# A change to a kernel

A Trainium2 kernel in raw Bass. Each change is traced through the code before it is run; then its result is given, and at the end why.

## The kernel

This version passes the check below. Parts that the changes do not touch are left out, as marked.

~~~python
from contextlib import ExitStack
import numpy as np
import concourse.bass as bass
from concourse import mybir
FP32 = mybir.dt.float32
BF16 = mybir.dt.bfloat16
I32 = mybir.dt.int32
ALU = mybir.AluOpType
ACT = mybir.ActivationFunctionType
AX = mybir.AxisListType
P = 128
def build(nc, x, adj, eps, W1, b1, rms_w, W2, b2, Wg, bg, F1, fb1, F2, fb2, out):
    B, N, D = x.shape
    H = W1.shape[1]
    E = Wg.shape[0]
    TOK = B * N
    NT = TOK // P
    TPB = N // P
    GT = 4
    GTOK = GT * P
    NG = NT // GT
    GPB = TPB // GT
    assert GPB == 2
    HC = H // P
    TILE = 256
    J = TILE // P
    NTILE = (2 * TOK + E * (TILE - 1)) // TILE
    MAXT = TOK // TILE
    R = TOK + TILE
    SPARE = NTILE - 2 * TOK // TILE
    ROW = D + 1
    NOWHERE = 1.0e6
    CW1, CB1, CW2, CB2 = 0, H, H + HC, H + HC + H
    WROW = CB2 + D
    BIG = 3.0e38
    slots = nc.dram_tensor("slots", [E * R + SPARE * TILE, ROW], FP32, kind="Internal").ap()
    pairs_out = nc.dram_tensor("pairs_out", [2 * TOK, D], FP32, kind="Internal").ap()
    ctx = ExitStack()
    with ctx:
        def sb(name, shape, dt=FP32):
            return ctx.enter_context(nc.sbuf_tensor(name, shape, dt))
        def sem(name):
            return ctx.enter_context(nc.semaphore(name))
        x_all = sb("x_all", [P, NT, D])
        adj_in = [sb(f"adj_in{i}", [P, GT, N]) for i in range(2)]
# ... lines 46 to 51 left out
        rows = [sb(f"rows{i}", [P, 2, GT, ROW]) for i in range(2)]
        xn2T = sb("xn2T", [P, GTOK])
        weights = sb("weights", [P, E, WROW])
# ... lines 55 to 60 left out
        NS = HC + E * HC + E
# ... lines 62 to 64 left out
        ident = sb("ident", [P, P])
# ... lines 66 to 69 left out
        ln_eps = sb("ln_eps", [P, TPB])
        rms_eps = sb("rms_eps", [P, TPB])
        falling = sb("falling", [P, GT, E])
        place_id = sb("place_id", [P, 2, NT])
        pad_rows = sb("pad_rows", [P, J, ROW])
        ss = sb("ss", [P, GT])
        rms_var = sb("rms_var", [P, GT])
# ... lines 77 to 86 left out
        top = sb("top", [P, 2, GT])
# ... lines 88 to 92 left out
        base = sb("base", [P, E])
        base0 = sb("base0", [P, E])
        place = sb("place", [P, GT, E])
        picked = sb("picked", [P, 2, GT, E])
        dest = [sb(f"dest{i}", [P, 2, GT], I32) for i in range(2)]
        gap = sb("gap", [P, NT])
        prob = sb("prob", [P, 2, NT])
        step_k = sb("step_k", [1, E, MAXT])
        t_cnt = sb("t_cnt", [1, E])
        t_gt = sb("t_gt", [1, E, MAXT])
# ... lines 103 to 113 left out
        tail = sb("tail", [1, E], I32)
        slot = [sb(f"slot{i}", [P, J, ROW]) for i in range(4)]
        xeT = [sb(f"xeT{i}", [P, TILE]) for i in range(2)]
        hT = [sb(f"hT{i}", [P, HC, TILE]) for i in range(2)]
        ye = [sb(f"ye{i}", [P, J, D]) for i in range(4)]
        goes = [sb(f"goes{i}", [P, J], I32) for i in range(4)]
        F1raw = adj_in[0][:, :, :].rearrange("p a n -> p (a n)").rearrange("p (c d) -> p c d", d=D)
        F2raw = adj_in[1][:, :, :].rearrange("p a n -> p (a n)").rearrange("p (e h) -> p e h", h=H)
        flat = [a[:, :, :].rearrange("p a n -> p (a n)") for a in adj_in]
        wcur = [flat[i // 2][:, (i % 2) * WROW:(i % 2 + 1) * WROW] for i in range(4)]
        Yin = [adj_in[i][:, 0:2, :].rearrange("p k (t d) -> p k t d", d=D) for i in range(2)]
        def bank(name):
            return ctx.enter_context(nc.psum_tensor(name, [P, 512], FP32))
        ps_t = [bank(f"ps_t{i}") for i in range(2)]
# ... lines 128 to 134 left out
        s_adj = [sem(f"adj_in_sem{i}") for i in range(2)]
        s_const = sem("const_in")
        s_eps = sem("eps_in")
        s_F1 = sem("F1_in")
        s_F2 = sem("F2_in")
# ... lines 140 to 147 left out
        s_evA = sem("adjT_even_ready")
        s_evD = sem("adjT_odd_ready")
# ... lines 150 to 160 left out
        s_x1 = sem("x1_ready")
# ... lines 162 to 167 left out
        s_row2 = sem("rows_second_ready")
# ... lines 169 to 173 left out
        s_base = sem("base_updated")
        s_dest = sem("dest_ready")
        s_scat = [sem(f"rows_scattered{i}") for i in range(2)]
        s_dve = sem("dve_order")
        s_act = sem("act_order")
        s_pool = sem("pool_order")
        s_turn = sem("pool_turns")
        s_turn_dve = sem("dve_turns")
        s_spare = sem("spare_rows_filled")
        s_tails = sem("tails_filled")
        s_table = sem("table_ready")
        s_wT = sem("weights_transposed")
        s_wTa = sem("weights_copied_act")
        s_wTd = sem("weights_copied_dve")
        s_fb1c = sem("fb1_copied")
        s_slot = [sem(f"slot_in{i}") for i in range(4)]
# ... lines 190 to 192 left out
        s_goes = sem("goes_ready")
# ... lines 194 to 196 left out
        s_l2 = sem("layer2_done")
        s_ye = sem("ye_ready")
        s_ysc = [sem(f"results_scattered{i}") for i in range(4)]
        s_exp = sem("exp_ready")
        s_yin = [sem(f"results_in{i}") for i in range(2)]
        s_out = sem("out_ready")
        s_stored = sem("out_stored")
        adj_g = adj.rearrange("b (h t p) m -> (b h) p t m", h=GPB, p=P)
        x_t = x.rearrange("b (t p) d -> p (b t) d", p=P)
        out_t = out.rearrange("b (t p) d -> p (b t) d", p=P)
        y_t = pairs_out.rearrange("(k t p) d -> p k t d", k=2, p=P)
        def wait(eng, s, v):
            if not (isinstance(v, int) and v <= 0):
                eng.wait_ge(s, v)
        class Order:
            def __init__(self, eng, s, links):
                self.eng, self.s, self.links, self.base, self.k = eng, s, links, 0, 0
            def step(self, base):
                self.base, self.k = base, 0
            def link(self, ins):
                self.k += 1
                ins.then_inc(self.s, 1)
                self.eng.wait_ge(self.s, self.base + self.k)
            def end(self):
                assert self.k <= self.links, self.k
                if self.k < self.links:
                    self.eng.sem_inc(self.s, self.links - self.k)
        def first_part(eng, step, last):
            def peeled(g):
                step(g, g % 2, g // 2)
            for g in range(4):
                peeled(g)
            with eng.Fori(2, B - 1) as b:
                for par in range(2):
                    step(b * 2 + par, par, b)
            for g in range(NG - 2, last + 1):
                peeled(g)
        def has(g, lag):
            return not isinstance(g, int) or 0 <= g - lag < NG
        LOOPED = (NTILE - 4) // 4
        def second_part(eng, step, lag):
            for t in range(4):
                step(t, t)
            with eng.Fori(1, 1 + LOOPED) as i:
                for k in range(4):
                    step(i * 4 + k, k)
            for t in range(4 + 4 * LOOPED, NTILE + lag):
                step(t, t % 4)
        def live(t, lag):
            return not isinstance(t, int) or 0 <= t - lag < NTILE
        def turn(t, k, n):
            return (t - k % n) // n if isinstance(t, int) else None
        block = ctx.enter_context(nc.Block())
        @block.sync
        def _(sp):
            sp.dma_start(epss[:, :], eps.to_broadcast([P, 1])).then_inc(s_eps, 16)
            sp.dma_start(x_all[:, 0:TPB, :], x_t[:, 0:TPB, :]).then_inc(s_x0, 16)
            sp.dma_start(adj_in[0][:, :, :], adj_g[0]).then_inc(s_adj[0], 16)
            sp.dma_start(adj_in[1][:, :, :], adj_g[1]).then_inc(s_adj[1], 16)
            sp.wait_ge(s_const, 16 * 9)
            sp.dma_start(x_all[:, TPB:NT, :], x_t[:, TPB:NT, :]).then_inc(s_xr, 16)
            with sp.Fori(1, B) as b:
                for par in range(2):
                    sp.wait_ge(s_tp, b * (2 * TPB) + (par - 1) * TPB)
                    sp.dma_start(adj_in[par][:, :, :],
                                 adj_g[bass.ds(b * 2 + par, 1)].rearrange("o p t m -> (o p) t m")
                                 ).then_inc(s_adj[par], 16)
            sp.wait_ge(s_tp, TPB * (NG - 1))
            sp.dma_start(F1raw, F1.rearrange("e (c p) d -> p (e c) d", p=P)).then_inc(s_F1, 16)
            sp.wait_ge(s_tp, TPB * NG)
            sp.dma_start(F2raw, F2.rearrange("e d h -> d e h")).then_inc(s_F2, 16)
            sp.wait_ge(s_table, 1)
            for e in range(E):
                row = sp.value_load(tail[0:1, e:e + 1], min_val=e * R, max_val=e * R + TOK)
                sp.dma_start(slots[bass.ds(row, TILE), :].rearrange("(p j) c -> p j c", j=J),
                             pad_rows[:, :, :]).then_inc(s_tails, 16)
            sp.wait_ge(s_tails, 16 * E)
            sp.wait_ge(s_spare, 16 * SPARE)
            sp.wait_ge(s_scat[0], 16 * GT * NG)
            sp.wait_ge(s_scat[1], 16 * GT * NG)
            sp.wait_ge(s_wTa, E)
            sp.wait_ge(s_wTd, E)
            sp.wait_ge(s_fb1c, 1)
            sp.wait_ge(s_fb2, 16)
            def load(t, k):
                expert = sp.value_load(table[0:1, 0, bass.ds(t, 1)], min_val=0, max_val=E - 1)
                first = sp.value_load(table[0:1, 1, bass.ds(t, 1)], min_val=0,
                                      max_val=E * R + (SPARE - 1) * TILE)
                wait(sp, s_eT, t - 3)
                wait(sp, s_goes, t - 3)
                sp.dma_start(slot[k][:, :, :], slots[bass.ds(first, TILE), :]
                             .rearrange("(p j) c -> p j c", j=J)).then_inc(s_slot[k], 16)
                wait(sp, s_l2, t - 3)
                wait(sp, s_ye, t - 3)
                sp.dma_start(wcur[k],
                             weights[:, bass.ds(expert, 1), :].rearrange("p o w -> p (o w)")
                             ).then_inc(s_wcur[k], 16)
            second_part(sp, load, 0)
            for b in range(B):
                if b == 0:
                    for k in range(4):
                        n = (NTILE + 3 - k) // 4
                        sp.wait_ge(s_ysc[k], 16 * J * n)
                if b >= 2:
                    sp.wait_ge(s_out, b - 1)
                for c in range(2):
                    sp.dma_start(Yin[b % 2][:, c, :, :], y_t[:, c, b * TPB:(b + 1) * TPB, :]).then_inc(s_yin[b % 2], 16)
        @block.tensor
        def _(pe):
            pe.wait_ge(s_ident, 1)
            def step(g, par, b):
                def T(m):
                    if m == 0:
                        pe.wait_ge(s_epsadd, 4 * g + 4)
# ... lines 311 to 345 left out
                    for j in range(GT):
                        ins = pe.transpose(ps_x[:, j * P:(j + 1) * P], rows[par][:, 0, j, 0:D], ident[:, :])
                    ins.then_inc(s_xT, 1)
                tm(4)
                if has(g, 2):
                    q = g - 2
                    pe.wait_ge(s_xTc, q + 1)
# ... lines 353 to 389 left out
                            ins = pe.matmul(ps_y[:, j * P:(j + 1) * P], siluT[:, c, j * P:(j + 1) * P],
                                            W2s[:, c, :], start=(c == 0), stop=(c == HC - 1))
                    ins.then_inc(s_y, 1)
                if has(g, 0):
                    M(TPB - 1)
                if isinstance(g, int) and g == 0:
                    pe.wait_ge(s_const, 16 * 9)
                    pe.transpose(ps_g[:, 0:NS], small[:, :], ident[0:NS, 0:NS]).then_inc(s_smallT, 1)
            first_part(pe, step, NG + 1)
            pe.wait_ge(s_F1, 16)
            pe.wait_ge(s_F2, 16)
            for e in range(E):
                if e == 0:
                    pe.wait_ge(s_evA, 4 * NG)
                    pe.wait_ge(s_evD, 4 * NG)
                wait(pe, s_wTa, e)
                for c in range(HC):
                    ins = pe.transpose(ps_t[0][:, c * P:(c + 1) * P], F1raw[:, e * HC + c, :], ident[:, :])
                ins.then_inc(s_wT, 1)
                wait(pe, s_wTd, e)
                for c in range(HC):
                    ins = pe.transpose(ps_t[1][:, c * P:(c + 1) * P], F2raw[:, e, c * P:(c + 1) * P], ident[:, :])
                ins.then_inc(s_wT, 1)
            ps_e = [ps_t[0], ps_t[1]]
            ps_1 = [ps_agg, ps_h[0], ps_h[1], ps_x]
            ps_2 = [ps_y, ps_g]
            def tile(t, k):
                if live(t, 0):
                    pe.wait_ge(s_slot[k], 16 * (t // 4 + 1) if isinstance(t, int) else t * 4 + (16 - 4 * k))
                    wait(pe, s_eTc, t - 1)
                    for j in range(J):
                        ins = pe.transpose(ps_e[k % 2][:, j * P:(j + 1) * P], slot[k][:, j, 0:D], ident[:, :])
                    ins.then_inc(s_eT, 1)
                if live(t, 1):
                    u, ku = t - 1, (k - 1) % 4
                    pe.wait_ge(s_eTc, u + 1)
                    pe.wait_ge(s_wcur[ku],
                               16 * (u // 4 + 1) if isinstance(u, int) else u * 4 + (16 - 4 * ku))
                    for c in range(HC):
                        wait(pe, s_reluD if c % 2 else s_reluA, 2 * (u - 1) + c // 2 + 1)
                        pe.matmul(ps_1[c][:, 0:TILE], wcur[ku][:, CW1 + c * P:CW1 + (c + 1) * P],
                                  xeT[ku % 2][:, :], start=True, stop=True).then_inc(s_l1, 1)
                if live(t, 2):
                    u, ku = t - 2, (k - 2) % 4
                    pe.wait_ge(s_reluA, 2 * u + 2)
                    pe.wait_ge(s_reluD, 2 * u + 2)
                    wait(pe, s_ye, u - 1)
                    for j in range(J):
                        for c in range(HC):
                            ins = pe.matmul(ps_2[ku % 2][:, j * P:(j + 1) * P], hT[ku % 2][:, c, j * P:(j + 1) * P],
                                            wcur[ku][:, CW2 + c * D:CW2 + (c + 1) * D],
                                            start=(c == 0), stop=(c == HC - 1))
                    ins.then_inc(s_l2, 1)
            second_part(pe, tile, 2)
        @block.scalar
        def _(act):
# ... lines 446 to 453 left out
            act.dma_start(W2s[:, 0:2, :], W2[0:H // 2, :].rearrange("(c p) d -> p c d", p=P)).then_inc(s_const, 16)
            act.dma_start(W2s[:, 2:4, :], W2[H // 2:H, :].rearrange("(c p) d -> p c d", p=P)).then_inc(s_const, 16)
            act.dma_start(weights[:, :, CB2:CB2 + D], fb2[None, :, :].to_broadcast([P, E, D])).then_inc(s_fb2, 16)
            def step(g, par, b):
                def evac(m):
                    if has(g, 0):
                        act.wait_ge(s_tp, TPB * g + m + 1)
                        wait(act, s_mm, TPB * g + m - 3)
                        act.activation(adjT[:, m % 4, :], ps_t[m % 2][:, :], ACT.Copy).then_inc(s_evA, 1)
# ... lines 463 to 476 left out
                    act.activation(xn2T[:, :], ps_x[:, :], ACT.Copy).then_inc(s_xTc, 1)
                    act.wait_ge(s_row1, q + 1)
                    act.activation(rows[par][:, 1, :, 0:D], rows[par][:, 0, :, 0:D], ACT.Copy).then_inc(s_row2, 1)
                evac(4)
                if isinstance(g, int) and g == 1:
                    act.wait_ge(s_smallc, 1)
                    act.activation(weights[:, :, CB1:CB1 + HC], fb1T.rearrange("p (e c) -> p e c", c=HC),
# ... lines 484 to 488 left out
                        act.wait_ge(s_hT, 4 * q + c + 1)
                        act.activation(siluT[:, c, :], ps_h[c % 2][:, :], ACT.Silu,
                                       scale=rmsT[:, c:c + 1]).then_inc(s_silu, 1)
                evac(6)
            first_part(act, step, NG + 1)
            for e in range(E):
                act.wait_ge(s_wT, 2 * e + 1)
                act.activation(weights[:, e, CW1:CW1 + H], ps_t[0][:, :], ACT.Copy).then_inc(s_wTa, 1)
            ps_1 = [ps_agg, ps_h[0], ps_h[1], ps_x]
            def tile(t, k):
                if live(t, 1):
                    u, ku = t - 1, (k - 1) % 4
                    for c in (0, 2):
                        act.wait_ge(s_l1, 4 * u + c + 1)
                        wait(act, s_l2, u - 1)
                        act.activation(hT[ku % 2][:, c, :], ps_1[c][:, 0:TILE], ACT.Relu,
                                       bias=wcur[ku][:, CB1 + c:CB1 + c + 1]).then_inc(s_reluA, 1)
            second_part(act, tile, 1)
            act.wait_ge(s_base, NG)
            act.activation(prob[:, 1, :], gap[:, :], ACT.Exp).then_inc(s_exp, 1)
            for b in range(B):
                act.wait_ge(s_out, b + 1)
                act.dma_start(out_t[:, b * TPB:(b + 1) * TPB, :],
                              x_all[:, b * TPB:(b + 1) * TPB, :]).then_inc(s_stored, 16)
            act.wait_ge(s_stored, 16 * B)
        @block.gpsimd
        def _(pool):
            order = Order(pool, s_pool, 4)
# ... lines 517 to 525 left out
                               pattern=[[-1, P]], channel_multiplier=1).then_inc(s_ident, 1)
            pool.affine_select(out=earlier[:, :], in_=earlier[:, :], compare_op=ALU.is_gt, fill=0.0, base=0,
                               pattern=[[1, P]], channel_multiplier=-1)
            pool.iota(place_id[:, :, :], [[TOK, 2], [P, NT]], base=0, channel_multiplier=1,
                      allow_small_or_imprecise_dtypes=True)
            pool.iota(falling[:, :, :], [[0, GT], [-1, E]], base=E, channel_multiplier=0,
                      allow_small_or_imprecise_dtypes=True)
            pool.iota(base0[:, :], [[R, E]], base=0, channel_multiplier=0, allow_small_or_imprecise_dtypes=True)
            pool.iota(step_k[:, :, :], [[0, E], [TILE, MAXT]], base=0, channel_multiplier=0,
                      allow_small_or_imprecise_dtypes=True)
            pool.iota(t_idx[:, :, :], [[1, NTILE], [0, E]], base=0, channel_multiplier=0,
                      allow_small_or_imprecise_dtypes=True)
            pool.iota(upto[:, :, :], [[1, E], [-1, E]], base=0, channel_multiplier=0,
                      allow_small_or_imprecise_dtypes=True)
            order.link(pool.memset(pad_rows[:, :, D:D + 1], NOWHERE))
            pool.memset(both_pad := both[:, GT:GT + 1, :], 0.0).then_inc(s_made, 1)
            pool.wait_ge(s_eps, 16)
            order.link(pool.tensor_scalar(eps_ident[:, :], ident[:, :], epss[:, 0:1], 1.0, ALU.mult, ALU.mult))
            def inv_sqrt(square_, eps_, scratch, result, n, s_done):
                order.link(pool.tensor_tensor(scratch, square_, eps_[:, 0:n], ALU.add))
                pool.tensor_tensor(result, scratch, minus_half[:, 0:n], ALU.pow).then_inc(s_done, 1)
# ... lines 547 to 560 left out
                r = E * R + n * TILE
                pool.dma_start(slots[r:r + TILE, :].rearrange("(p j) c -> p j c", j=J),
                               pad_rows[:, :, :]).then_inc(s_spare, 16)
            def scatter_rows(g, par, c):
                for j in range(GT):
                    pool.indirect_dma_start(
                        out=slots, out_offset=bass.IndirectOffsetOnAxis(ap=dest[1 - par][:, c, j:j + 1], axis=0),
                        in_=rows[1 - par][:, c, j, :], in_offset=None,
                        bounds_check=E * R - 1, oob_is_err=True).then_inc(s_scat[1 - par], 16)
            def step(g, par, b):
# ... lines 571 to 586 left out
                    x_plus_b2(b)
                if has(g, 3):
                    for c in range(2):
                        scatter_rows(g, par, c)
                if par == 1 and has(g, -1):
                    pool.wait_ge(s_mv1, b + 2)
                    inv_sqrt(mv1[:, :, 1], ln_eps, ve1[:, :], rstd1[:, :], TPB, s_rs1)
# ... lines 594 to 597 left out
                    inv_sqrt(mv2[:, :, 1], ln_eps, ve2[:, :], rstd2[:, :], GT, s_rs2)
                order.end()
            first_part(pool, step, NG + 2)
            def scatter(t, k):
                if live(t, 2):
                    u, ku = t - 2, (k - 2) % 4
                    pool.wait_ge(s_ye, u + 1)
                    pool.sem_inc(s_turn, 1)
                    for j in range(J):
                        pool.indirect_dma_start(
                            out=pairs_out, out_offset=bass.IndirectOffsetOnAxis(ap=goes[ku][:, j:j + 1], axis=0),
                            in_=ye[ku][:, j, :], in_offset=None,
                            bounds_check=2 * TOK - 1, oob_is_err=False).then_inc(s_ysc[ku], 16)
            second_part(pool, scatter, 2)
        @block.vector
        def _(dve):
            order = Order(dve, s_dve, 21)
            order.step(0)
            def token_tile(t):
                return x_all[:, t, :] if isinstance(t, int) else x_all[:, bass.ds(t, 1), :].rearrange("p o d -> p (o d)")
# ... lines 618 to 640 left out
            def step(g, par, b):
                order.step((g + 1) * 21)
                def evac(m):
                    if has(g, 0):
                        dve.wait_ge(s_tp, TPB * g + m + 1)
                        wait(dve, s_mm, TPB * g + m - 3)
                        dve.tensor_copy(adjT[:, m % 4, :], ps_t[m % 2][:, :]).then_inc(s_evD, 1)
                evac(1)
                if has(g, 2):
                    q = g - 2
                    wait(dve, s_scat[par], (q // 2) * 128 if isinstance(q, int) else (q - par) * 64)
                    pv = place_id[:, :, q * GT:(q + 1) * GT] if isinstance(q, int) else place_id[:, :, bass.ds(q * GT, GT)]
                    dve.tensor_copy(rows[par][:, :, :, D], pv)
                    dve.wait_ge(s_rs2, q + 1)
                    for j in range(GT):
                        ins = dve.tensor_scalar(rows[par][:, 0, j, 0:D], token_tile(q * GT + j), mv2[:, j, 0:1],
# ... lines 657 to 673 left out
                if has(g, 2):
# ... lines 675 to 689 left out
                                                                ALU.mult, ALU.add))
                            src = rest
                    dve.tensor_tensor(both[:, 0:GT, :], onehot[:, 0, :, :], onehot[:, 1, :, :], ALU.add).then_inc(s_both, 1)
                    gv = gap[:, q * GT:(q + 1) * GT] if isinstance(q, int) else gap[:, bass.ds(q * GT, GT)]
                    order.link(dve.tensor_tensor(gv, top[:, 1, :], top[:, 0, :], ALU.subtract))
                if par == 1 and has(g, -1):
                    if isinstance(b, int) and b == 0:
                        dve.wait_ge(s_xr, 16)
# ... lines 698 to 759 left out
            dve.scalar_tensor_tensor(table[:, 1, :], t_e[:, :], float(R), t_o[:, :], ALU.mult, ALU.add)
            dve.tensor_scalar(table[:, 0, :], t_e[:, :], float(E - 1), None, ALU.min).then_inc(s_table, 1)
            order.end()
            for e in range(E):
                dve.wait_ge(s_wT, 2 * e + 2)
                dve.tensor_copy(weights[:, e, CW2:CW2 + H], ps_t[1][:, :]).then_inc(s_wTd, 1)
            ps_e = [ps_t[0], ps_t[1]]
            ps_1 = [ps_agg, ps_h[0], ps_h[1], ps_x]
            ps_2 = [ps_y, ps_g]
            def tile(t, k):
                if live(t, 0):
                    dve.wait_ge(s_eT, t + 1)
                    wait(dve, s_ysc[k], (t // 4) * 16 * J if isinstance(t, int) else (t - k) * (4 * J))
                    dve.tensor_copy(goes[k][:, :], slot[k][:, :, D]).then_inc(s_goes, 1)
                    wait(dve, s_l1, 4 * (t - 1))
                    dve.tensor_copy(xeT[k % 2][:, :], ps_e[k % 2][:, 0:TILE]).then_inc(s_eTc, 1)
                if live(t, 1):
                    u, ku = t - 1, (k - 1) % 4
                    for c in (1, 3):
                        dve.wait_ge(s_l1, 4 * u + c + 1)
                        wait(dve, s_l2, u - 1)
                        dve.tensor_scalar(hT[ku % 2][:, c, :], ps_1[c][:, 0:TILE],
                                          wcur[ku][:, CB1 + c:CB1 + c + 1], 0.0,
                                          ALU.add, ALU.max).then_inc(s_reluD, 1)
                if live(t, 2):
                    u, ku = t - 2, (k - 2) % 4
                    dve.wait_ge(s_l2, u + 1)
                    wait(dve, s_ysc[ku], (u // 4) * 16 * J if isinstance(u, int) else (u - ku) * (4 * J))
                    dve.tensor_tensor(ye[ku][:, :, :], ps_2[ku % 2][:, 0:TILE].rearrange("p (j d) -> p j d", d=D),
                                      wcur[ku][:, None, CB2:CB2 + D].broadcast_to([P, J, D]), ALU.add).then_inc(s_ye, 1)
            second_part(dve, tile, 2)
            order.step((NG + 4) * 21)
            dve.wait_ge(s_exp, 1)
            order.link(dve.tensor_scalar(prob[:, 0, :], prob[:, 1, :], 1.0, None, ALU.add))
            order.link(dve.reciprocal(prob[:, 0, :], prob[:, 0, :]))
            order.link(dve.tensor_tensor(prob[:, 1, :], prob[:, 1, :], prob[:, 0, :], ALU.mult))
            for b in range(B):
                dve.wait_ge(s_yin[b % 2], 32 * (b // 2 + 1))
                for c in range(2):
                    for j in range(TPB):
                        t = b * TPB + j
                        ins = dve.scalar_tensor_tensor(x_all[:, t, :], Yin[b % 2][:, c, j, :], prob[:, c, t:t + 1],
                                                       x_all[:, t, :], ALU.mult, ALU.add)
                    if c == 0:
                        order.link(ins)
                ins.then_inc(s_out, 1)
_INS = ["x", "adj", "L0_gnn_epsilon", "L0_gnn_W1", "L0_gnn_b1", "L0_gnn_rms_weight", "L0_gnn_W2", "L0_gnn_b2",
        "L0_ffn_Wg", "L0_ffn_bg", "L0_ffn_W1", "L0_ffn_b1", "L0_ffn_W2", "L0_ffn_b2"]
def kernel(**inputs):
# ... lines 809 to 811 left out
    arrays, args = {}, []
    for name in _INS:
# ... lines 814 to 816 left out
        arrays[f"in_{name}"] = a
        args.append(nc.dram_tensor(f"in_{name}", a.shape, mybir.dt.from_np(a.dtype), kind="ExternalInput").ap())
    shape = inputs["x"].shape
    args.append(nc.dram_tensor("out_0", shape, FP32, kind="ExternalOutput").ap())
    build(nc, *args)
    r = run_bass_kernel_spmd(nc, [arrays], core_ids=[0])
    return r.results[0]["out_0"]
~~~

## The check

Each version is built for the chip and then run in the instruction-level simulator with its race detector on. The run must end, and the outputs must be finite and agree with the reference within bounds. A version can fail by a data race, a semaphore race, a deadlock, NaN or inf, wrong values, a read of memory that it has not written, or a refusal by the build. The simulator fills memory that was never written with NaN and refuses most reads of bytes that still belong to an earlier tile. The race detector takes semaphore waits and drains, with what follows from them, as order. Queue order serves between TensorE's matmuls and transposes, except in the row-tile case below; on another engine it does not order a compute instruction's write after an earlier compute instruction's read, whatever the distance. It also counts as data races, when nothing orders them, two engines on one PSUM bank and 32-partition quadrant, reads included; two matmuls from different row tiles of one tiling mode into one bank and quadrant; and two Pool instructions in which different Q7 cores both read or both write the same 16 partitions, the cores being counted from each operand's start partition. A wait on an engine's compute instruction covers its earlier compute instructions. Most reads of SBUF or PSUM bytes last written under another tensor's name are refused, padding included.

## Change 1, to the kernel above

~~~diff
--- before.py
+++ after.py
@@ -9,6 +9,7 @@
 ACT = mybir.ActivationFunctionType
 AX = mybir.AxisListType
 P = 128
+TILE = 384
 def build(nc, x, adj, eps, W1, b1, rms_w, W2, b2, Wg, bg, F1, fb1, F2, fb2, out):
     B, N, D = x.shape
     H = W1.shape[1]
@@ -22,19 +23,17 @@
     GPB = TPB // GT
     assert GPB == 2
     HC = H // P
-    TILE = 256
     J = TILE // P
     NTILE = (2 * TOK + E * (TILE - 1)) // TILE
-    MAXT = TOK // TILE
+    MAXT = -(-TOK // TILE)
     R = TOK + TILE
-    SPARE = NTILE - 2 * TOK // TILE
-    ROW = D + 1
-    NOWHERE = 1.0e6
+    SPARE = NTILE - -(-2 * TOK // TILE)
+    ID, GAP, CHOICE = D, D + 1, D + 2
+    ROW = D + 3
     CW1, CB1, CW2, CB2 = 0, H, H + HC, H + HC + H
     WROW = CB2 + D
     BIG = 3.0e38
     slots = nc.dram_tensor("slots", [E * R + SPARE * TILE, ROW], FP32, kind="Internal").ap()
-    pairs_out = nc.dram_tensor("pairs_out", [2 * TOK, D], FP32, kind="Internal").ap()
     ctx = ExitStack()
     with ctx:
         def sb(name, shape, dt=FP32):
@@ -70,7 +69,7 @@
         ln_eps = sb("ln_eps", [P, TPB])
         rms_eps = sb("rms_eps", [P, TPB])
         falling = sb("falling", [P, GT, E])
-        place_id = sb("place_id", [P, 2, NT])
+        token_id = sb("token_id", [P, NT])
         pad_rows = sb("pad_rows", [P, J, ROW])
         ss = sb("ss", [P, GT])
         rms_var = sb("rms_var", [P, GT])
@@ -95,8 +94,6 @@
         place = sb("place", [P, GT, E])
         picked = sb("picked", [P, 2, GT, E])
         dest = [sb(f"dest{i}", [P, 2, GT], I32) for i in range(2)]
-        gap = sb("gap", [P, NT])
-        prob = sb("prob", [P, 2, NT])
         step_k = sb("step_k", [1, E, MAXT])
         t_cnt = sb("t_cnt", [1, E])
         t_gt = sb("t_gt", [1, E, MAXT])
@@ -116,12 +113,16 @@
         xeT = [sb(f"xeT{i}", [P, TILE]) for i in range(2)]
         hT = [sb(f"hT{i}", [P, HC, TILE]) for i in range(2)]
         ye = [sb(f"ye{i}", [P, J, D]) for i in range(4)]
+        share = [sb(f"share{i}", [P, J]) for i in range(4)]
+        share_e = [sb(f"share_e{i}", [P, J]) for i in range(4)]
+        share_n = [sb(f"share_n{i}", [P, J]) for i in range(4)]
+        share_d = [sb(f"share_d{i}", [P, J]) for i in range(4)]
+        yb = [sb(f"yb{i}", [P, J, D]) for i in range(2)]
         goes = [sb(f"goes{i}", [P, J], I32) for i in range(4)]
         F1raw = adj_in[0][:, :, :].rearrange("p a n -> p (a n)").rearrange("p (c d) -> p c d", d=D)
         F2raw = adj_in[1][:, :, :].rearrange("p a n -> p (a n)").rearrange("p (e h) -> p e h", h=H)
         flat = [a[:, :, :].rearrange("p a n -> p (a n)") for a in adj_in]
         wcur = [flat[i // 2][:, (i % 2) * WROW:(i % 2 + 1) * WROW] for i in range(4)]
-        Yin = [adj_in[i][:, 0:2, :].rearrange("p k (t d) -> p k t d", d=D) for i in range(2)]
         def bank(name):
             return ctx.enter_context(nc.psum_tensor(name, [P, 512], FP32))
         ps_t = [bank(f"ps_t{i}") for i in range(2)]
@@ -178,6 +179,7 @@
         s_act = sem("act_order")
         s_pool = sem("pool_order")
         s_turn = sem("pool_turns")
+        s_dve2 = sem("dve_share_order")
         s_turn_dve = sem("dve_turns")
         s_spare = sem("spare_rows_filled")
         s_tails = sem("tails_filled")
@@ -197,14 +199,13 @@
         s_l2 = sem("layer2_done")
         s_ye = sem("ye_ready")
         s_ysc = [sem(f"results_scattered{i}") for i in range(4)]
-        s_exp = sem("exp_ready")
-        s_yin = [sem(f"results_in{i}") for i in range(2)]
-        s_out = sem("out_ready")
-        s_stored = sem("out_stored")
+        s_exp = sem("share_exp_ready")
+        s_share = sem("share_ready")
+        s_yb = sem("biased_result_ready")
+        s_stored = sem("x1_stored")
         adj_g = adj.rearrange("b (h t p) m -> (b h) p t m", h=GPB, p=P)
         x_t = x.rearrange("b (t p) d -> p (b t) d", p=P)
-        out_t = out.rearrange("b (t p) d -> p (b t) d", p=P)
-        y_t = pairs_out.rearrange("(k t p) d -> p k t d", k=2, p=P)
+        out_t = out[0:TOK, :].rearrange("(t p) d -> p t d", p=P)
         def wait(eng, s, v):
             if not (isinstance(v, int) and v <= 0):
                 eng.wait_ge(s, v)
@@ -247,6 +248,11 @@
         def turn(t, k, n):
             return (t - k % n) // n if isinstance(t, int) else None
         block = ctx.enter_context(nc.Block())
+        def fill_tails(eng, experts):
+            for e in experts:
+                row = eng.value_load(tail[0:1, e:e + 1], min_val=e * R, max_val=e * R + TOK)
+                eng.dma_start(slots[bass.ds(row, TILE), :].rearrange("(p j) c -> p j c", j=J),
+                              pad_rows[:, :, :]).then_inc(s_tails, 16)
         @block.sync
         def _(sp):
             sp.dma_start(epss[:, :], eps.to_broadcast([P, 1])).then_inc(s_eps, 16)
@@ -255,27 +261,36 @@
             sp.dma_start(adj_in[1][:, :, :], adj_g[1]).then_inc(s_adj[1], 16)
             sp.wait_ge(s_const, 16 * 9)
             sp.dma_start(x_all[:, TPB:NT, :], x_t[:, TPB:NT, :]).then_inc(s_xr, 16)
-            with sp.Fori(1, B) as b:
+            def load_group(b):
                 for par in range(2):
+                    g = b * 2 + par
                     sp.wait_ge(s_tp, b * (2 * TPB) + (par - 1) * TPB)
-                    sp.dma_start(adj_in[par][:, :, :],
-                                 adj_g[bass.ds(b * 2 + par, 1)].rearrange("o p t m -> (o p) t m")
-                                 ).then_inc(s_adj[par], 16)
+                    src = adj_g[g] if isinstance(g, int) else adj_g[bass.ds(g, 1)].rearrange("o p t m -> (o p) t m")
+                    sp.dma_start(adj_in[par][:, :, :], src).then_inc(s_adj[par], 16)
+                    if has(g, 4):
+                        store_x1(g - 4)
+            def store_x1(q):
+                sp.wait_ge(s_x1, q + 1)
+                a, z = q * GT, (q + 1) * GT
+                dst, src = ((out_t[:, a:z, :], x_all[:, a:z, :]) if isinstance(q, int) else
+                            (out_t[:, bass.ds(a, GT), :], x_all[:, bass.ds(a, GT), :]))
+                sp.dma_start(dst, src).then_inc(s_stored, 16)
+            load_group(1)
+            with sp.Fori(2, B) as b:
+                load_group(b)
             sp.wait_ge(s_tp, TPB * (NG - 1))
             sp.dma_start(F1raw, F1.rearrange("e (c p) d -> p (e c) d", p=P)).then_inc(s_F1, 16)
             sp.wait_ge(s_tp, TPB * NG)
             sp.dma_start(F2raw, F2.rearrange("e d h -> d e h")).then_inc(s_F2, 16)
+            for q in range(NG - 4, NG):
+                store_x1(q)
             sp.wait_ge(s_table, 1)
-            for e in range(E):
-                row = sp.value_load(tail[0:1, e:e + 1], min_val=e * R, max_val=e * R + TOK)
-                sp.dma_start(slots[bass.ds(row, TILE), :].rearrange("(p j) c -> p j c", j=J),
-                             pad_rows[:, :, :]).then_inc(s_tails, 16)
+            fill_tails(sp, range(0, E // 2))
             sp.wait_ge(s_tails, 16 * E)
-            sp.wait_ge(s_spare, 16 * SPARE)
+            sp.wait_ge(s_spare, 16 * (SPARE + 1))
             sp.wait_ge(s_scat[0], 16 * GT * NG)
             sp.wait_ge(s_scat[1], 16 * GT * NG)
-            sp.wait_ge(s_wTa, E)
-            sp.wait_ge(s_wTd, E)
+            sp.wait_ge(s_wTa, 2 * E)
             sp.wait_ge(s_fb1c, 1)
             sp.wait_ge(s_fb2, 16)
             def load(t, k):
@@ -284,26 +299,25 @@
                                       max_val=E * R + (SPARE - 1) * TILE)
                 wait(sp, s_eT, t - 3)
                 wait(sp, s_goes, t - 3)
+                wait(sp, s_share, t - 3)
                 sp.dma_start(slot[k][:, :, :], slots[bass.ds(first, TILE), :]
                              .rearrange("(p j) c -> p j c", j=J)).then_inc(s_slot[k], 16)
                 wait(sp, s_l2, t - 3)
-                wait(sp, s_ye, t - 3)
+                wait(sp, s_yb, t - 3)
                 sp.dma_start(wcur[k],
                              weights[:, bass.ds(expert, 1), :].rearrange("p o w -> p (o w)")
                              ).then_inc(s_wcur[k], 16)
             second_part(sp, load, 0)
-            for b in range(B):
-                if b == 0:
-                    for k in range(4):
-                        n = (NTILE + 3 - k) // 4
-                        sp.wait_ge(s_ysc[k], 16 * J * n)
-                if b >= 2:
-                    sp.wait_ge(s_out, b - 1)
-                for c in range(2):
-                    sp.dma_start(Yin[b % 2][:, c, :, :], y_t[:, c, b * TPB:(b + 1) * TPB, :]).then_inc(s_yin[b % 2], 16)
         @block.tensor
         def _(pe):
             pe.wait_ge(s_ident, 1)
+            def expert_weights(n):
+                e = n // 2
+                wait(pe, s_wTa, n - 1)
+                for c in range(HC):
+                    src = F2raw[:, e, c * P:(c + 1) * P] if n % 2 else F1raw[:, e * HC + c, :]
+                    ins = pe.transpose(ps_t[n % 2][:, c * P:(c + 1) * P], src, ident[:, :])
+                ins.then_inc(s_wT, 1)
             def step(g, par, b):
                 def T(m):
                     if m == 0:
@@ -346,6 +360,9 @@
                     for j in range(GT):
                         ins = pe.transpose(ps_x[:, j * P:(j + 1) * P], rows[par][:, 0, j, 0:D], ident[:, :])
                     ins.then_inc(s_xT, 1)
+                if isinstance(g, int) and g == NG + 1:
+                    for n in range(E, 2 * E):
+                        expert_weights(n)
                 tm(4)
                 if has(g, 2):
                     q = g - 2
@@ -390,26 +407,19 @@
                             ins = pe.matmul(ps_y[:, j * P:(j + 1) * P], siluT[:, c, j * P:(j + 1) * P],
                                             W2s[:, c, :], start=(c == 0), stop=(c == HC - 1))
                     ins.then_inc(s_y, 1)
+                if isinstance(g, int) and g == NG:
+                    pe.wait_ge(s_F1, 16)
+                    pe.wait_ge(s_F2, 16)
+                    pe.wait_ge(s_evA, 4 * NG)
+                    pe.wait_ge(s_evD, 4 * NG)
+                    for n in range(E):
+                        expert_weights(n)
                 if has(g, 0):
                     M(TPB - 1)
                 if isinstance(g, int) and g == 0:
                     pe.wait_ge(s_const, 16 * 9)
                     pe.transpose(ps_g[:, 0:NS], small[:, :], ident[0:NS, 0:NS]).then_inc(s_smallT, 1)
             first_part(pe, step, NG + 1)
-            pe.wait_ge(s_F1, 16)
-            pe.wait_ge(s_F2, 16)
-            for e in range(E):
-                if e == 0:
-                    pe.wait_ge(s_evA, 4 * NG)
-                    pe.wait_ge(s_evD, 4 * NG)
-                wait(pe, s_wTa, e)
-                for c in range(HC):
-                    ins = pe.transpose(ps_t[0][:, c * P:(c + 1) * P], F1raw[:, e * HC + c, :], ident[:, :])
-                ins.then_inc(s_wT, 1)
-                wait(pe, s_wTd, e)
-                for c in range(HC):
-                    ins = pe.transpose(ps_t[1][:, c * P:(c + 1) * P], F2raw[:, e, c * P:(c + 1) * P], ident[:, :])
-                ins.then_inc(s_wT, 1)
             ps_e = [ps_t[0], ps_t[1]]
             ps_1 = [ps_agg, ps_h[0], ps_h[1], ps_x]
             ps_2 = [ps_y, ps_g]
@@ -433,7 +443,7 @@
                     u, ku = t - 2, (k - 2) % 4
                     pe.wait_ge(s_reluA, 2 * u + 2)
                     pe.wait_ge(s_reluD, 2 * u + 2)
-                    wait(pe, s_ye, u - 1)
+                    wait(pe, s_yb, u - 1)
                     for j in range(J):
                         for c in range(HC):
                             ins = pe.matmul(ps_2[ku % 2][:, j * P:(j + 1) * P], hT[ku % 2][:, c, j * P:(j + 1) * P],
@@ -454,6 +464,10 @@
             act.dma_start(W2s[:, 0:2, :], W2[0:H // 2, :].rearrange("(c p) d -> p c d", p=P)).then_inc(s_const, 16)
             act.dma_start(W2s[:, 2:4, :], W2[H // 2:H, :].rearrange("(c p) d -> p c d", p=P)).then_inc(s_const, 16)
             act.dma_start(weights[:, :, CB2:CB2 + D], fb2[None, :, :].to_broadcast([P, E, D])).then_inc(s_fb2, 16)
+            def copy_weights(n):
+                act.wait_ge(s_wT, n + 1)
+                at = CW2 if n % 2 else CW1
+                act.activation(weights[:, n // 2, at:at + H], ps_t[n % 2][:, :], ACT.Copy).then_inc(s_wTa, 1)
             def step(g, par, b):
                 def evac(m):
                     if has(g, 0):
@@ -477,6 +491,9 @@
                     act.activation(xn2T[:, :], ps_x[:, :], ACT.Copy).then_inc(s_xTc, 1)
                     act.wait_ge(s_row1, q + 1)
                     act.activation(rows[par][:, 1, :, 0:D], rows[par][:, 0, :, 0:D], ACT.Copy).then_inc(s_row2, 1)
+                if isinstance(g, int) and g == NG + 1:
+                    for n in range(E, 2 * E):
+                        copy_weights(n)
                 evac(4)
                 if isinstance(g, int) and g == 1:
                     act.wait_ge(s_smallc, 1)
@@ -489,13 +506,19 @@
                         act.wait_ge(s_hT, 4 * q + c + 1)
                         act.activation(siluT[:, c, :], ps_h[c % 2][:, :], ACT.Silu,
                                        scale=rmsT[:, c:c + 1]).then_inc(s_silu, 1)
+                if isinstance(g, int) and g == NG:
+                    for n in range(E):
+                        copy_weights(n)
                 evac(6)
             first_part(act, step, NG + 1)
-            for e in range(E):
-                act.wait_ge(s_wT, 2 * e + 1)
-                act.activation(weights[:, e, CW1:CW1 + H], ps_t[0][:, :], ACT.Copy).then_inc(s_wTa, 1)
+            act.wait_ge(s_table, 1)
+            fill_tails(act, range(E // 2, E))
             ps_1 = [ps_agg, ps_h[0], ps_h[1], ps_x]
             def tile(t, k):
+                if live(t, 0):
+                    act.wait_ge(s_slot[k], 16 * (t // 4 + 1) if isinstance(t, int) else t * 4 + (16 - 4 * k))
+                    wait(act, s_share, t - 3)
+                    act.activation(share_e[k][:, :], slot[k][:, :, GAP], ACT.Exp).then_inc(s_exp, 1)
                 if live(t, 1):
                     u, ku = t - 1, (k - 1) % 4
                     for c in (0, 2):
@@ -503,14 +526,15 @@
                         wait(act, s_l2, u - 1)
                         act.activation(hT[ku % 2][:, c, :], ps_1[c][:, 0:TILE], ACT.Relu,
                                        bias=wcur[ku][:, CB1 + c:CB1 + c + 1]).then_inc(s_reluA, 1)
-            second_part(act, tile, 1)
-            act.wait_ge(s_base, NG)
-            act.activation(prob[:, 1, :], gap[:, :], ACT.Exp).then_inc(s_exp, 1)
-            for b in range(B):
-                act.wait_ge(s_out, b + 1)
-                act.dma_start(out_t[:, b * TPB:(b + 1) * TPB, :],
-                              x_all[:, b * TPB:(b + 1) * TPB, :]).then_inc(s_stored, 16)
-            act.wait_ge(s_stored, 16 * B)
+                if live(t, 2):
+                    u, ku = t - 2, (k - 2) % 4
+                    act.wait_ge(s_share, u + 1)
+                    act.wait_ge(s_yb, u + 1)
+                    wait(act, s_ysc[ku], (u // 4) * 16 * J if isinstance(u, int) else (u - ku) * (4 * J))
+                    for j in range(J):
+                        ins = act.activation(ye[ku][:, j, :], yb[ku % 2][:, j, :], ACT.Copy, scale=share[ku][:, j:j + 1])
+                    ins.then_inc(s_ye, 1)
+            second_part(act, tile, 2)
         @block.gpsimd
         def _(pool):
             order = Order(pool, s_pool, 4)
@@ -526,8 +550,11 @@
                                pattern=[[-1, P]], channel_multiplier=1).then_inc(s_ident, 1)
             pool.affine_select(out=earlier[:, :], in_=earlier[:, :], compare_op=ALU.is_gt, fill=0.0, base=0,
                                pattern=[[1, P]], channel_multiplier=-1)
-            pool.iota(place_id[:, :, :], [[TOK, 2], [P, NT]], base=0, channel_multiplier=1,
+            pool.iota(token_id[:, :], [[P, NT]], base=0, channel_multiplier=1,
                       allow_small_or_imprecise_dtypes=True)
+            for i in range(2):
+                for c in range(2):
+                    pool.memset(rows[i][:, c, :, CHOICE:CHOICE + 1], float(c))
             pool.iota(falling[:, :, :], [[0, GT], [-1, E]], base=E, channel_multiplier=0,
                       allow_small_or_imprecise_dtypes=True)
             pool.iota(base0[:, :], [[R, E]], base=0, channel_multiplier=0, allow_small_or_imprecise_dtypes=True)
@@ -537,7 +564,8 @@
                       allow_small_or_imprecise_dtypes=True)
             pool.iota(upto[:, :, :], [[1, E], [-1, E]], base=0, channel_multiplier=0,
                       allow_small_or_imprecise_dtypes=True)
-            order.link(pool.memset(pad_rows[:, :, D:D + 1], NOWHERE))
+            order.link(pool.iota(pad_rows[:, :, ID], [[1, J]], base=TOK, channel_multiplier=J,
+                                 allow_small_or_imprecise_dtypes=True))
             pool.memset(both_pad := both[:, GT:GT + 1, :], 0.0).then_inc(s_made, 1)
             pool.wait_ge(s_eps, 16)
             order.link(pool.tensor_scalar(eps_ident[:, :], ident[:, :], epss[:, 0:1], 1.0, ALU.mult, ALU.mult))
@@ -561,6 +589,8 @@
                 r = E * R + n * TILE
                 pool.dma_start(slots[r:r + TILE, :].rearrange("(p j) c -> p j c", j=J),
                                pad_rows[:, :, :]).then_inc(s_spare, 16)
+            pool.dma_start(out[TOK:TOK + TILE, :].rearrange("(p j) d -> p j d", j=J),
+                           pad_rows[:, :, 0:D]).then_inc(s_spare, 16)
             def scatter_rows(g, par, c):
                 for j in range(GT):
                     pool.indirect_dma_start(
@@ -587,7 +617,12 @@
                     x_plus_b2(b)
                 if has(g, 3):
                     for c in range(2):
-                        scatter_rows(g, par, c)
+                        if not (isinstance(g, int) and g == NG + 1 and c == 0):
+                            scatter_rows(g, par, c)
+                if isinstance(g, int) and g == NG:
+                    pool.wait_ge(s_dest, g - 1)
+                    pool.wait_ge(s_row2, g - 1)
+                    scatter_rows(g + 1, 1 - par, 0)
                 if par == 1 and has(g, -1):
                     pool.wait_ge(s_mv1, b + 2)
                     inv_sqrt(mv1[:, :, 1], ln_eps, ve1[:, :], rstd1[:, :], TPB, s_rs1)
@@ -598,17 +633,27 @@
                     inv_sqrt(mv2[:, :, 1], ln_eps, ve2[:, :], rstd2[:, :], GT, s_rs2)
                 order.end()
             first_part(pool, step, NG + 2)
-            def scatter(t, k):
+            pool.wait_ge(s_stored, 16 * NG)
+            pool.wait_ge(s_spare, 16 * (SPARE + 1))
+            def add_results(t, k):
                 if live(t, 2):
                     u, ku = t - 2, (k - 2) % 4
                     pool.wait_ge(s_ye, u + 1)
+                    pool.wait_ge(s_goes, u + 1)
+                    prev = u - 1
+                    if not (isinstance(u, int) and u == 0):
+                        pool.wait_ge(s_ysc[(ku - 1) % 4],
+                                     (prev // 4 + 1) * 16 * J if isinstance(u, int)
+                                     else prev * (4 * J) + (4 - (ku - 1) % 4) * (4 * J))
                     pool.sem_inc(s_turn, 1)
                     for j in range(J):
                         pool.indirect_dma_start(
-                            out=pairs_out, out_offset=bass.IndirectOffsetOnAxis(ap=goes[ku][:, j:j + 1], axis=0),
-                            in_=ye[ku][:, j, :], in_offset=None,
-                            bounds_check=2 * TOK - 1, oob_is_err=False).then_inc(s_ysc[ku], 16)
-            second_part(pool, scatter, 2)
+                            out=out, out_offset=bass.IndirectOffsetOnAxis(ap=goes[ku][:, j:j + 1], axis=0),
+                            in_=ye[ku][:, j, :], in_offset=None, bounds_check=TOK + TILE - 1,
+                            compute_op=ALU.add).then_inc(s_ysc[ku], 16)
+            second_part(pool, add_results, 2)
+            for k in range(4):
+                pool.wait_ge(s_ysc[k], 16 * J * ((NTILE + 3 - k) // 4))
         @block.vector
         def _(dve):
             order = Order(dve, s_dve, 21)
@@ -649,8 +694,8 @@
                 if has(g, 2):
                     q = g - 2
                     wait(dve, s_scat[par], (q // 2) * 128 if isinstance(q, int) else (q - par) * 64)
-                    pv = place_id[:, :, q * GT:(q + 1) * GT] if isinstance(q, int) else place_id[:, :, bass.ds(q * GT, GT)]
-                    dve.tensor_copy(rows[par][:, :, :, D], pv)
+                    ids = token_id[:, q * GT:(q + 1) * GT] if isinstance(q, int) else token_id[:, bass.ds(q * GT, GT)]
+                    dve.tensor_copy(rows[par][:, :, :, ID], ids[:, None, :].broadcast_to([P, 2, GT]))
                     dve.wait_ge(s_rs2, q + 1)
                     for j in range(GT):
                         ins = dve.tensor_scalar(rows[par][:, 0, j, 0:D], token_tile(q * GT + j), mv2[:, j, 0:1],
@@ -690,8 +735,8 @@
                                                                 ALU.mult, ALU.add))
                             src = rest
                     dve.tensor_tensor(both[:, 0:GT, :], onehot[:, 0, :, :], onehot[:, 1, :, :], ALU.add).then_inc(s_both, 1)
-                    gv = gap[:, q * GT:(q + 1) * GT] if isinstance(q, int) else gap[:, bass.ds(q * GT, GT)]
-                    order.link(dve.tensor_tensor(gv, top[:, 1, :], top[:, 0, :], ALU.subtract))
+                    order.link(dve.tensor_tensor(rows[par][:, :, :, GAP], top[:, 1, None, :].broadcast_to([P, 2, GT]),
+                                                 top[:, 0, None, :].broadcast_to([P, 2, GT]), ALU.subtract))
                 if par == 1 and has(g, -1):
                     if isinstance(b, int) and b == 0:
                         dve.wait_ge(s_xr, 16)
@@ -760,19 +805,26 @@
             dve.scalar_tensor_tensor(table[:, 1, :], t_e[:, :], float(R), t_o[:, :], ALU.mult, ALU.add)
             dve.tensor_scalar(table[:, 0, :], t_e[:, :], float(E - 1), None, ALU.min).then_inc(s_table, 1)
             order.end()
-            for e in range(E):
-                dve.wait_ge(s_wT, 2 * e + 2)
-                dve.tensor_copy(weights[:, e, CW2:CW2 + H], ps_t[1][:, :]).then_inc(s_wTd, 1)
             ps_e = [ps_t[0], ps_t[1]]
             ps_1 = [ps_agg, ps_h[0], ps_h[1], ps_x]
             ps_2 = [ps_y, ps_g]
+            shares = Order(dve, s_dve2, 2)
             def tile(t, k):
                 if live(t, 0):
                     dve.wait_ge(s_eT, t + 1)
                     wait(dve, s_ysc[k], (t // 4) * 16 * J if isinstance(t, int) else (t - k) * (4 * J))
-                    dve.tensor_copy(goes[k][:, :], slot[k][:, :, D]).then_inc(s_goes, 1)
+                    dve.tensor_copy(goes[k][:, :], slot[k][:, :, ID]).then_inc(s_goes, 1)
                     wait(dve, s_l1, 4 * (t - 1))
                     dve.tensor_copy(xeT[k % 2][:, :], ps_e[k % 2][:, 0:TILE]).then_inc(s_eTc, 1)
+                    shares.step(t * 2)
+                    dve.wait_ge(s_exp, t + 1)
+                    dve.tensor_scalar(share_d[k][:, :], share_e[k][:, :], 1.0, None, ALU.add)
+                    shares.link(dve.scalar_tensor_tensor(share_n[k][:, :], share_e[k][:, :], -1.0, slot[k][:, :, CHOICE],
+                                                         ALU.add, ALU.mult))
+                    shares.link(dve.reciprocal(share_d[k][:, :], share_d[k][:, :]))
+                    wait(dve, s_ye, t - 3)
+                    dve.scalar_tensor_tensor(share[k][:, :], share_n[k][:, :], 1.0, share_d[k][:, :],
+                                             ALU.add, ALU.mult).then_inc(s_share, 1)
                 if live(t, 1):
                     u, ku = t - 1, (k - 1) % 4
                     for c in (1, 3):
@@ -784,25 +836,10 @@
                 if live(t, 2):
                     u, ku = t - 2, (k - 2) % 4
                     dve.wait_ge(s_l2, u + 1)
-                    wait(dve, s_ysc[ku], (u // 4) * 16 * J if isinstance(u, int) else (u - ku) * (4 * J))
-                    dve.tensor_tensor(ye[ku][:, :, :], ps_2[ku % 2][:, 0:TILE].rearrange("p (j d) -> p j d", d=D),
-                                      wcur[ku][:, None, CB2:CB2 + D].broadcast_to([P, J, D]), ALU.add).then_inc(s_ye, 1)
+                    wait(dve, s_ye, u - 1)
+                    dve.tensor_tensor(yb[ku % 2][:, :, :], ps_2[ku % 2][:, 0:TILE].rearrange("p (j d) -> p j d", d=D),
+                                      wcur[ku][:, None, CB2:CB2 + D].broadcast_to([P, J, D]), ALU.add).then_inc(s_yb, 1)
             second_part(dve, tile, 2)
-            order.step((NG + 4) * 21)
-            dve.wait_ge(s_exp, 1)
-            order.link(dve.tensor_scalar(prob[:, 0, :], prob[:, 1, :], 1.0, None, ALU.add))
-            order.link(dve.reciprocal(prob[:, 0, :], prob[:, 0, :]))
-            order.link(dve.tensor_tensor(prob[:, 1, :], prob[:, 1, :], prob[:, 0, :], ALU.mult))
-            for b in range(B):
-                dve.wait_ge(s_yin[b % 2], 32 * (b // 2 + 1))
-                for c in range(2):
-                    for j in range(TPB):
-                        t = b * TPB + j
-                        ins = dve.scalar_tensor_tensor(x_all[:, t, :], Yin[b % 2][:, c, j, :], prob[:, c, t:t + 1],
-                                                       x_all[:, t, :], ALU.mult, ALU.add)
-                    if c == 0:
-                        order.link(ins)
-                ins.then_inc(s_out, 1)
 _INS = ["x", "adj", "L0_gnn_epsilon", "L0_gnn_W1", "L0_gnn_b1", "L0_gnn_rms_weight", "L0_gnn_W2", "L0_gnn_b2",
         "L0_ffn_Wg", "L0_ffn_bg", "L0_ffn_W1", "L0_ffn_b1", "L0_ffn_W2", "L0_ffn_b2"]
 def kernel(**inputs):
@@ -817,7 +854,8 @@
         arrays[f"in_{name}"] = a
         args.append(nc.dram_tensor(f"in_{name}", a.shape, mybir.dt.from_np(a.dtype), kind="ExternalInput").ap())
     shape = inputs["x"].shape
-    args.append(nc.dram_tensor("out_0", shape, FP32, kind="ExternalOutput").ap())
+    tokens = shape[0] * shape[1]
+    args.append(nc.dram_tensor("out_0", (tokens + TILE, shape[2]), FP32, kind="ExternalOutput").ap())
     build(nc, *args)
     r = run_bass_kernel_spmd(nc, [arrays], core_ids=[0])
-    return r.results[0]["out_0"]
+    return r.results[0]["out_0"][:tokens].reshape(shape)
~~~

### Trace

1. The diff in order.
 - `TILE` goes from 256 to 384 and becomes global. `MAXT` and `SPARE` round up, and `ROW` becomes D+3 (`ID`, `GAP`, `CHOICE`).
 - `pairs_out`, `gap`, `prob`, `place_id` and `Yin` go. `token_id`, `share*` and `yb` come.
 - Semaphores: `s_dve2`, `s_share`, `s_yb` are new; `s_exp` and `s_stored` change meaning.
 - SP: x1 is stored to `out` per group, tail fills are split with ACT, and the waits change.
 - PE: expert transposes move into steps NG and NG+1. ACT makes all the weight copies, plus the exponentials and `ye`.
 - Pool: token ids, `CHOICE` memsets, pad ids, pad rows of `out`, an early scatter, accumulating result scatters.
 - DVE: ids, `GAP`, shares and `yb`; the combine at the end goes. The host crops the output.

2. Shapes. GPB=2 and GT=4 give TPB=8 and N=1024. The D-wide transposes and the W2s slices give D=128, HC=4, H=512. F1raw has 4096/128=32 chunks, so E=8. J=3. PSUM slices are 384 of 512 fp32, one bank. WROW=1156, so two `wcur` take 2312 of 4096.

3. Does 384 break the tiling? Tiles total at most floor((2·TOK+8·383)/384)=NTILE and at least ceil(2·TOK/384), so spare tiles number at most SPARE. Taking TOK=8192: NTILE=50, SPARE=7, MAXT=22. A tail starting at e·R+TOK ends at (e+1)·R exactly. The table lines are left out; the printed inputs to them agree.

4. Pad rows. Ids are TOK+p·J+j, laid as `(p j)`, so distinct over 384 rows and at most TOK+383, equal to `bounds_check`. Are `GAP` and `CHOICE` of `pad_rows` written? The zero fill is not printed; the hunks show only the id column. If the fill covers the whole tile they are zero. The deciding line is left out and does not decide here.

5. Can one accumulating DMA repeat a row? The Trainium skill's DMA page warns that duplicate indices in one DMA keep only one addend. A tile holds one expert, a token enters an expert once, and pads are distinct: no repeat, also across j=0..2. Across tiles, u waits `s_ysc` of u-1: u=1 waits s_ysc[0]≥48; u=4 waits s_ysc[3]≥48; in the loop prev=4m+kp gives 12·prev+(4-kp)·12=48(m+1). The last tile follows the same form. Rows of `out` are initialised first: `s_stored` 16·NG and `s_spare` 16·(SPARE+1) are full totals.

6. x1 stores. Groups 4..NG-1 trigger stores of 0..NG-5; the tail stores NG-4..NG-1, so all NG once. SP waits `s_x1` q+1 with q=g-4, while group g-1 is already issued, so PE and DVE can reach x1 of g-4. The increment of `s_x1` is in left-out lines; its unit is taken as one per group and not guessed further.

7. `CHOICE`, `GAP`, `ID` in `rows`. Pool memsets `CHOICE` once, and a later `order.link` wait covers it before any scatter. `ID` and `GAP` on DVE follow the `s_scat[par]` wait. `s_dest` follows `s_both`, which precedes `GAP` on DVE; dest needs the counts from `both`, and the link at `GAP` holds DVE until it lands.

8. Early scatter, Pool step NG: could it deadlock? It waits `s_dest` NG-1 before issuing `s_rs2` for NG. Were dest computed one DVE step later, DVE would first need that `s_rs2`. The old final `order.step((NG+4)*21)`, with one slot for the table, fits DVE steps ending at NG+1, so group NG-1's dest is in has(g,2), and group NG-2's in step NG. That step waits only `s_rs2` NG-1. `scatter_rows(g+1, 1-par, 0)` picks rows[par], dest[par], s_scat[par], group NG-2; step NG+1 skips c=0 only. The sum stays 128 per group.

9. Expert weights. Step NG, n=0..7: `s_evA`, `s_evD` at 4·NG free both ps_t banks; n waits copy n-2 through `s_wTa` n-1, so each bank alternates PE then ACT. ACT copies after Silu, PE transposes after `s_y`: no cycle. In NG+1 PE raises `s_xT` first, ACT takes xn2T, waits `s_row1`, then copies; `s_row1` needs DVE and `s_rs2` from Pool step NG, whose waits are met in step NG. SP waits `s_wTa` 16=2E before `wcur` covers adj_in, so the removed `s_wTd` loses nothing.

10. Share chain. share_d and share_n: t=0 links to 1 and 2, t=4 to 9 and 10. The unlinked `tensor_scalar` is covered by the next link's wait. Does rewriting share_d[k] at t race with its read at t-4? Links at t-3 sit after that read on DVE, and their waits cover it. share_e[k] is guarded by `s_share` t-3, share[k] by `s_ye` t-3. Values: choice 0 gives 1/(1+e), choice 1 gives e/(1+e). Right.

11. Result buffers. yb[ku%2] at u waits `s_ye` u-1, so the read of u-2 is done. ps_2 waits `s_yb` u-1. ye[ku] waits `s_ysc[ku]` 48·(u//4). goes[k] waits the same count for its slot, and Pool waits `s_goes`. slot[k] waits eT, goes and share; share implies the exponential. wcur[k] waits `s_l2` and `s_yb` t-3.

12. Cycle in the second part? DVE step t needs `s_ye` t-3, made in ACT step t-2, which needs `s_yb` t-3 from DVE step t-2. ACT step t needs `s_yb` t-1, made by DVE step t from `s_l2` t-1, made by PE step t from relus of t-2, done in step t-1. `s_exp` t+1 comes at the head of ACT step t. SP's load t needs `s_yb` t-3, DVE step t-2. Drains through t=NTILE+1 use the same lag on ACT, PE, DVE and Pool.

13. Operand legality. Copy with `scale=share[ku][:, j:j+1]`: the skill's ScalarE page allows a [128,1] scale pointer for an ACTIVATE; any builder limit on Copy is not stated. Accumulate on the GpSimd queue is where it is allowed. ACT's tail DMAs follow `s_table`, and their counts join SP's at the 16·E total.

14. Weighing. No fault follows from the printed lines. The riskiest access is the accumulating scatter into `out`, closed by the `s_ysc[(ku - 1) % 4]` wait and the `s_stored` wait. Unseen lines (pad fill, `s_x1` unit) and the Copy scale leave some doubt. The forecast is a pass.

Verdict before the run: it passes the check (chance of passing: 77 in 100).

### Result

The version passed the check.

## Why change 1 passed

A near version failed with a data race:

~~~text
RaceCondition: Single-core race (core 0)
WRITE(share_d) without proper synchronization with prior op READ(share_d) which is DVE instruction #935, but this WRITE is only synchronized with DVE instructions through #934.
Prior Instruction I-4464 : DVE TensorScalarPtr wait:S[dve_share_order]>=2 out=[dt.float32@share0_set:[[3, 128], [1, 3]]] in=[dt.float32@share_n_set:[[3, 128], [1, 3]], 1, dt.float32@share_d_set:[[3, 128], [1, 3]]] op0=AluOpType.add reverse0=False op1=AluOpType.mult reverse1=False apply_transpose=False is_tensor_scalar_addr=False is_scalar_tensor_tensor=True is_tensor_tensor_scan=False negate_second_output=False  update:S[share_ready]++1
[cut]
~~~

From that version to this one:

~~~diff
--- before.py
+++ after.py
@@ -116,6 +116,6 @@
         share = [sb(f"share{i}", [P, J]) for i in range(4)]
         share_e = [sb(f"share_e{i}", [P, J]) for i in range(4)]
-        share_n = sb("share_n", [P, J])
-        share_d = sb("share_d", [P, J])
+        share_n = [sb(f"share_n{i}", [P, J]) for i in range(4)]
+        share_d = [sb(f"share_d{i}", [P, J]) for i in range(4)]
         yb = [sb(f"yb{i}", [P, J, D]) for i in range(2)]
         goes = [sb(f"goes{i}", [P, J], I32) for i in range(4)]
@@ -819,10 +819,10 @@
                     shares.step(t * 2)
                     dve.wait_ge(s_exp, t + 1)
-                    dve.tensor_scalar(share_d[:, :], share_e[k][:, :], 1.0, None, ALU.add)
-                    shares.link(dve.scalar_tensor_tensor(share_n[:, :], share_e[k][:, :], -1.0, slot[k][:, :, CHOICE],
+                    dve.tensor_scalar(share_d[k][:, :], share_e[k][:, :], 1.0, None, ALU.add)
+                    shares.link(dve.scalar_tensor_tensor(share_n[k][:, :], share_e[k][:, :], -1.0, slot[k][:, :, CHOICE],
                                                          ALU.add, ALU.mult))
-                    shares.link(dve.reciprocal(share_d[:, :], share_d[:, :]))
+                    shares.link(dve.reciprocal(share_d[k][:, :], share_d[k][:, :]))
                     wait(dve, s_ye, t - 3)
-                    dve.scalar_tensor_tensor(share[k][:, :], share_n[:, :], 1.0, share_d[:, :],
+                    dve.scalar_tensor_tensor(share[k][:, :], share_n[k][:, :], 1.0, share_d[k][:, :],
                                              ALU.add, ALU.mult).then_inc(s_share, 1)
                 if live(t, 1):
~~~

The share chain is where the near version broke. The final `scalar_tensor_tensor` reads `share_d` and raises only `s_share`, which DVE never waits on. In the near version `share_d` was one buffer. The message names the read with `wait:S[dve_share_order]>=2` and output `share0_set`, so tile 0. The unsynchronised write is likely tile 1's `dve.tensor_scalar(share_d[:, :], ...)`: by then the last covering DVE wait is the link on the reciprocal, likely #934, one short of the read #935. `share_n` was exposed likewise; no run shows it named.

With `share_d[k]` and `share_n[k]` the same bytes return at tile 4. By then tile 1's `shares.link` has waited for `dve_share_order` 3 and 4, on instructions after tile 0's read. A second cover exists: `dve.wait_ge(s_exp, t + 1)` follows ACT's `wait(act, s_share, t - 3)`, at tile 4 the value 1, the completion of that very read.

The deciding rule is the check's, and the message applies it: queue order on DVE does not order a compute instruction's write after an earlier compute instruction's read, while a wait on an engine's compute instruction covers its earlier compute instructions. Whether the near version would go wrong on a chip is not run.

The trace in hindsight. The forecast was right. Step 10 decided it: it asked whether rewriting `share_d[k]` races with the read at t-4 and closed it with the links at t-3. Its link counts recount: 1 and 2 at t=0, 9 and 10 at t=4. 

Step 14 named the scatter into `out` as riskiest, while the near version broke in the share chain; step 5's waits of 48 recount. Steps 4, 6, 7 and 8 leaned on left-out lines (pad fill, unit of `s_x1`, the dest chain, DVE's last step), and step 3 took TOK=8192 as an example. The pass settles for this check, the build included, the pad fill, the store order, the early scatter, the space and the Copy with a pointer scale.

To carry over. When a per-tile scratch buffer is added on DVE, find the wait that covers its last reader before the next write of the same bytes; if that reader raises only a semaphore for another engine, rotate the buffer until a later linked instruction or a returning semaphore covers it.
